# A change to a kernel

A Trainium2 kernel in Tile. Each change is traced through the code before it is run; then its result is given, and at the end why.

## The inputs

The reference program's inputs, by name, type and shape:

~~~text
L0_attn_a_x: float32 [16, 256, 128]
L0_attn_a_Wq: float32 [128, 128]
L0_attn_a_bq: float32 [128]
L0_attn_a_Wk: float32 [128, 128]
L0_attn_a_bk: float32 [128]
L0_attn_a_Wv: float32 [128, 128]
L0_attn_a_bv: float32 [128]
L0_attn_b_w_tor: float32 [128, 128]
L0_attn_b_b_tor: float32 [128]
L0_attn_b_in_proj_w: float32 [384, 128]
L0_attn_b_in_proj_b: float32 [384]
L0_attn_b_out_w: float32 [128, 128]
L0_attn_b_out_b: float32 [128]
L0_ffn_Wr: float32 [128, 8]
L0_ffn_Wg: float32 [8, 128, 512]
L0_ffn_Wu: float32 [8, 128, 512]
L0_ffn_Wd: float32 [8, 512, 128]
~~~

## The kernel

This version passes the check below. Parts that the changes do not touch are left out, as marked.

~~~python
import math
from contextlib import ExitStack
import numpy as np
import concourse.bass as bass
import concourse.tile as tile
from concourse import mybir
from concourse._compat import with_exitstack
F32 = mybir.dt.float32
I32 = mybir.dt.int32
SP = mybir.EngineType.SP
SYNC = mybir.DependencyInfo(mybir.DependencyClass.Sync, mybir.DependencyReason.DATA)
AF = mybir.ActivationFunctionType
ALU = mybir.AluOpType
AX = mybir.AxisListType
PSUM = bass.MemoryType.PSUM
P = 128
S, T, C = 16, 256, 128
H, D = 16, 8
BS = 64
NE, HID = 8, 512
NHC = HID // P
NQ = T // BS
NG = S // 2
TQ = NG * P
CH = 512
NTOK = NQ * TQ
TOP = 2
TT = 256
LISTED = 2
def full(n):
    return (TOP * n * TQ - (NE - 1) * TT) // TT
ALL = (TOP * NTOK + (NE - 1) * TT) // TT
LISTS = [full(LISTED)] + [full(n) - full(n - 1) for n in range(LISTED + 1, NQ)]
LISTS.append(ALL - sum(LISTS))
KMAX = max(LISTS)
READY = [sum(LISTS[:-1]) + NE - 1] * LISTED
READY += [(TOP * n * TQ + NE * (TT - 1)) // TT for n in range(LISTED + 1, NQ + 1)]
NJ = NTOK // TT
RW = 132
EPS = 1e-5
SCALE = float(np.float32(1.0 / math.sqrt(D)))
RW_SCALE = 0.5 / math.sqrt(12)
NEG = -1e30
K_ID, K_HM, K_PM, K_M4, K_BIAS, K_DESC = 0, 128, 132, 148, 164, 196
K_ONE, K_TRI, K_STEP, K_LOW, K_NUM = 204, 332, 460, 476, 540
K_DEST = K_NUM + KMAX
K_PAD = K_DEST + TOP * NQ * NG
K_ROW = K_PAD + 2 * KMAX
K_FIRST = K_ROW + 2
K_END = K_FIRST + NE
B_Q, B_K, B_TOR, B_IQ, B_IK, B_IV = range(6)
def _constants():
    p = np.arange(P)[:, None]
    h = np.arange(H)[None, :]
    c = np.zeros((P, K_END), np.float32)
    c[:, K_ID : K_ID + P] = np.eye(P)
    c[:, K_HM : K_HM + 4] = (p // D) % 4 == np.arange(4)[None, :]
    c[:, K_PM : K_PM + H] = p // 64 == h % 2
    c[:, K_M4 : K_M4 + H] = p // 32 == h % 4
    eye = np.eye(S)
    band = eye + np.roll(eye, 1, axis=1) + np.roll(eye, -1, axis=1)
    pair = np.full((32, 32), NEG)
    pair[:S, :S] = band
    pair[S:, S:] = band
    c[:, K_BIAS : K_BIAS + 32] = np.tile(pair, (4, 1))
    c[:, K_DESC : K_DESC + NE] = NE - np.arange(NE)
    c[:, K_ONE : K_ONE + P] = 1.0
    c[:, K_TRI : K_TRI + P] = (p < np.arange(P)[None, :]) - 1.0
    c[:, K_STEP : K_STEP + NJ] = TT * np.arange(NJ)
    c[:, K_LOW : K_LOW + NE * NE] = np.tril(np.ones((NE, NE))).reshape(1, -1)
    c[:, K_NUM : K_NUM + KMAX] = TT * np.arange(KMAX)
    place = np.arange(NQ * NG)[None, :, None] * P + p[:, :, None]
    c[:, K_DEST : K_DEST + TOP * NQ * NG] = (TOP * place + np.arange(TOP)).reshape(P, -1)
    pad = TOP * NTOK + TT * np.arange(KMAX)[None, :, None] + 2 * p[:, :, None] + np.arange(2)
    c[:, K_PAD : K_PAD + 2 * KMAX] = pad.reshape(P, 2 * KMAX)
    c[:, K_ROW : K_ROW + 2] = 2 * p + np.arange(2)
    c[:, K_FIRST : K_FIRST + NE] = NTOK * np.arange(NE)
    return c
@with_exitstack
# ... lines 80 to 98 left out
):
    nc = tc.nc
    const = ctx.enter_context(tc.tile_pool(name="const", bufs=1))
    p1 = ctx.enter_context(tc.tile_pool(name="p1", bufs=1))
    p2 = ctx.enter_context(tc.tile_pool(name="p2", bufs=2))
    p6 = ctx.enter_context(tc.tile_pool(name="p6", bufs=6))
    p3 = ctx.enter_context(tc.tile_pool(name="p3", bufs=3))
    dram = ctx.enter_context(tc.tile_pool(name="dram", bufs=1, space=bass.MemoryType.DRAM))
    ps_gu = ctx.enter_context(tc.tile_pool(name="ps_gu", bufs=3, space=PSUM))
    ps_acc = ctx.enter_context(tc.tile_pool(name="ps_acc", bufs=1, space=PSUM))
    ps_sc = ctx.enter_context(tc.tile_pool(name="ps_sc", bufs=2, space=PSUM))
    ps_mm = ctx.enter_context(tc.tile_pool(name="ps_mm", bufs=2, space=PSUM))
    xq = [const.tile([P, NG, C], F32, name=f"xq{q}") for q in range(NQ)]
    def load_x(q, gs):
        return [
            nc.sync.dma_start(
                out=xq[q][s2 * BS : (s2 + 1) * BS, gs],
                in_=x.rearrange("(g s) t c -> s t g c", s=2)[s2, q * BS : (q + 1) * BS, gs],
            )
            for s2 in range(2)
        ]
    def load(name, src, shape, engine):
        t = const.tile(shape, F32, name=name)
        late.append(engine.dma_start(out=t, in_=src))
        return t
    late = []
# ... lines 125 to 141 left out
    ob_bc = load("ob_bc", out_b.partition_broadcast(P), [P, C], nc.sync)
    def const_of(at, n):
        return k_late[:, at - K_DESC : at - K_DESC + n]
    ident = k_sb[:, K_ID : K_ID + P]
# ... lines 146 to 148 left out
    minus_half = const.tile([P, NG], F32, name="minus_half")
    nc.gpsimd.memset(minus_half, -0.5)
    def value_tiles(name, n, mask):
        tiles = [const.tile([P, n, H, D + 1], F32, name=f"{name}{i}") for i in range(2)]
        for t in tiles:
            for j in range(n):
                nc.gpsimd.tensor_copy(t[:, j, :, D], mask)
        return tiles
# ... lines 157 to 160 left out
    ones = const_of(K_ONE, P)
    tri = const_of(K_TRI, P)
    step = const_of(K_STEP, NJ)
    low = const_of(K_LOW, NE * NE).rearrange("p (a b) -> p a b", b=NE)
    pads = const_of(K_PAD, 2 * KMAX).rearrange("p (i b) -> p i b", b=2)
    in_tile = const_of(K_ROW, 2)
    number = const_of(K_NUM, KMAX)
    first_row = const_of(K_FIRST, NE)
    no_pads = const.tile([P, 2], F32, name="no_pads")
    nc.gpsimd.memset(no_pads, 0.0)
    none_done = const.tile([P, NE], F32, name="none_done")
    nc.gpsimd.memset(none_done, 0.0)
    rows = [const.tile([P, NG, TOP, RW], F32, name=f"rows{i}") for i in range(2)]
    for t in rows:
        nc.gpsimd.memset(t[:, :, :, C + 1 : RW], 0.0)
    runs = [const.tile([P, NG + NG, NE], F32, name=f"runs{i}") for i in range(2)]
    for t in runs:
        nc.gpsimd.memset(t[:, 0:NG], 0.0)
    sorted_in = [dram.tile([NE * NTOK, RW], F32, name=f"sorted_in{i}") for i in range(2)]
    results = [dram.tile([TOP * NTOK + KMAX * TT, C], F32, name=f"results{i}") for i in range(2)]
    zero = const.tile([P, TT // P * RW], F32, name="zero")
    nc.gpsimd.memset(zero, 0.0)
    def fill(layer):
        put = nc.sync.dma_start(
            out=sorted_in[layer]
            .rearrange("(e n) r -> e (n r)", e=NE)[:, 0 : TT * RW]
            .rearrange("e (p r) -> p e r", p=P),
            in_=zero.unsqueeze(1).to_broadcast([P, NE, TT // P * RW]),
        )
        before[layer] = [put.ins]
        late.append(put)
    before, after, puts = {}, {}, {}
    for layer in range(2):
        fill(layer)
    def follow(ins, others):
        for other in others:
            tc.add_manual_dep(ins, other.name, SYNC, reason="rows by places read at run time")
    beat, att_last = [None], [None]
    arrived = [None]
    def behind_now(put):
        if beat[0] is not None:
            follow(put.ins, beat)
        return put
    def psum(name):
        return ps_mm.tile([P, 512], F32, tag="mm", name=name)
    def layernorm_t(q, halves, name, put, keep=None, own=None):
        mv = p2.tile([P, NG, 2], F32, tag="mv", name=f"mv_{name}")
        rstd = p2.tile([P, NG], F32, tag="rstd", name=f"rs_{name}")
        ln = {}
        for half in halves:
            stats = p2.tile([P, 4, 6], F32, tag="stats", name=f"st_{name}_{half}")
# ... lines 212 to 218 left out
            veps = p2.tile([P, 4], F32, tag="veps", name=f"ve_{name}_{half}")
# ... lines 220 to 222 left out
        for half in halves:
            if keep is None:
                ln[half] = p2.tile([P, 4, C], F32, tag="ln", name=f"ln_{name}_{half}")
# ... lines 226 to 239 left out
        for half in halves:
# ... lines 241 to 248 left out
            yield
    def add_row(q, half, row):
        xs = xq[q][:, 4 * half : 4 * half + 4]
        nc.gpsimd.tensor_tensor(xs, xs, row.unsqueeze(1).to_broadcast([P, 4, C]), ALU.add)
    q_scale = const.tile([P, 4], F32, name="q_scale")
# ... lines 254 to 259 left out
    for col in (B_Q, B_IQ):
        q_bias[col] = const.tile([P, 4], F32, name=f"q_bias{col}")
        nc.vector.tensor_scalar(q_bias[col], q_scale, b_sb[:, col : col + 1], None, ALU.mult)
    def queries(qT, src, w, col, name):
        pq = psum(f"q_{name}")
        nc.tensor.matmul(pq, lhsT=w, rhs=src, start=True, stop=True)
        for r in range(4):
            nc.scalar.activation(
                qT[:, :, r, :], pq.rearrange("p (a k) -> p a k", k=qT.shape[3]),
                AF.Identity, bias=q_bias[col][:, r : r + 1], scale=q_scale[:, r : r + 1],
            )
    def keys(kx, src, w, col, name):
        pk = psum(f"k_{name}")
        nc.tensor.matmul(pk, lhsT=w, rhs=src, start=True, stop=True)
        kT = p2.tile([P, CH], F32, tag="kT", name=f"kT_{name}")
        nc.scalar.activation(kT, pk, AF.Identity, bias=b_sb[:, col : col + 1])
        yield
        for j in range(4):
            behind_now(nc.vector.tensor_scalar(kx[:, j, :], kT, head_masks[j], None, ALU.mult))
    def spread(t, pt, n):
        k = P // n
        return (
            t, pt.rearrange("p (a k) -> p a k", k=k).unsqueeze(2).to_broadcast([P, CH // k, n, k])
        )
    def values(vt, src, g, n, w, name):
        pv = psum(f"v_{name}")
        for a in range(n):
# ... lines 287 to 298 left out
    def divided(o, name):
        o = o.rearrange("p (h d) -> p h d", d=D + 1)
        rec = p2.tile([P, H], F32, tag="rec", name=f"rec_{name}")
        nc.vector.reciprocal(rec, o[:, :, D])
        att = p2.tile([P, H, D], F32, tag="att", name=f"att_{name}")
        att_last[0] = nc.vector.tensor_tensor(
            att, o[:, :, 0:D], rec.unsqueeze(2).to_broadcast([P, H, D]), ALU.mult
        ).ins
        return att.rearrange("p h d -> p (h d)")
    ready = {}
    def prepare_a(q, half):
        n = f"A{q}_{half}"
        lnT = p2.tile([P, CH // BS, 2, BS], F32, tag="src", name=f"lnT_{n}")
        qT = p2.tile([P, CH // BS, 4, BS], F32, tag="qT", name=f"q_{n}")
        kx = p2.tile([P, 4, CH], F32, tag="kx", name=f"k_{n}")
        def put(_, pt):
            nc.scalar.copy(*spread(lnT, pt, 2))
        yield from layernorm_t(q, [half], n, put, own=lambda half: add_row(q, half, bv_bc))
        yield from keys(kx, lnT[:, :, 0], wk_sb, B_K, n)
        queries(qT, lnT[:, :, 0], wq_sb, B_Q, n)
        ready[q, half] = lnT, qT, kx
        yield
    def attention_a(q, half):
        lnT, qT, kx = ready.pop((q, half))
        for g in range(4 * half, 4 * half + 4):
# ... lines 324 to 327 left out
            ex = p2.tile([P, 2, 8, BS], F32, tag="ex", name=f"ex_{n}")
            for b in range(2):
                sc = ps_sc.tile([P, 512], F32, tag="sc", name=f"sc_{n}_{b}")
# ... lines 331 to 339 left out
                mx = p3.tile([P, 16], F32, tag="mx", name=f"mx_{n}_{b}")
# ... lines 341 to 347 left out
            eT = p2.tile([P, 2, 4, P], F32, tag="eT", name=f"eT_{n}")
# ... lines 349 to 371 left out
    def normal_b(q):
        lnT = p1.tile([P, BS, S], F32, tag="lnT", name=f"lnB_{q}")
        def put(half, pt):
            nc.scalar.copy(
                lnT.rearrange("c t s -> c s t")[:, 8 * half : 8 * half + 8, :],
                pt.rearrange("c (s t) -> c s t", t=BS),
            )
        yield from layernorm_t(
            q, range(2), f"B{q}", put, own=lambda half: add_row(q, half, ob_bc)
        )
        ready[q] = lnT.rearrange("c t s -> c (t s)")
    def prepare_b(q, half):
        n = f"B{q}_{half}"
        xt = p2.tile([P, CH // 32, 4, 32], F32, tag="src", name=f"xt_{n}")
        qT = p2.tile([P, CH // 32, 4, 32], F32, tag="qT", name=f"q_{n}")
        kx = p2.tile([P, 4, CH], F32, tag="kx", name=f"k_{n}")
        px = psum(f"xt_{n}")
        nc.tensor.matmul(
            px, lhsT=wt_sb, rhs=ready[q][:, half * CH : (half + 1) * CH], start=True, stop=True
        )
        nc.scalar.activation(
            *spread(xt, px, 4), AF.Identity, bias=b_sb[:, B_TOR : B_TOR + 1]
        )
        yield
        yield from keys(kx, xt[:, :, 0], wi_sb[:, P : 2 * P], B_IK, n)
        queries(qT, xt[:, :, 0], wi_sb[:, 0:P], B_IQ, n)
        ready[q, half] = xt, qT, kx
        yield
    outs = {}
    def attention_b(q, half):
        xt, qT, kx = ready.pop((q, half))
        if half == 0:
            outs[q] = p1.tile([P, S, BS], F32, tag="oT", name=f"oT_{q}")
        oT = outs[q]
        def turn(g, att):
            pot = psum(f"ot_B{q}_{g}")
            nc.tensor.transpose(pot[:, 0:P], att, ident)
            nc.scalar.activation(
                oT.rearrange("c s t -> c t s")[:, 8 * g : 8 * g + 8, :],
                pot[:, 0:P].rearrange("c (t s) -> c t s", s=S),
                AF.Identity, bias=b_sb[:, B_IV : B_IV + 1],
            )
        pending = None
        for dg in range(2 * half, 2 * half + 2):
# ... lines 416 to 419 left out
            ex = p2.tile([P, 2, H, 32], F32, tag="ex", name=f"ex_B{q}_{dg}")
            for gg in range(2):
                g = 2 * dg + gg
                n = f"B{q}_{dg}_{gg}"
                sc = ps_sc.tile([P, 512], F32, tag="sc", name=f"sc_{n}")
# ... lines 425 to 432 left out
                sb = p2.tile([P, H, 32], F32, tag="sb", name=f"sb_{n}")
# ... lines 434 to 438 left out
                mx = p3.tile([P, 16], F32, tag="mx", name=f"mx_{n}")
# ... lines 440 to 445 left out
            for gg in range(2):
# ... lines 447 to 455 left out
                eT = p2.tile([P, 2, 4, P], F32, tag="eT", name=f"eT_{n}")
# ... lines 457 to 476 left out
    def finish_b(q):
        oT = outs.pop(q)
        for half in range(2):
            py = psum(f"y_B{q}_{half}")
            for i in range(4):
                s0 = 2 * (4 * half + i)
                nc.tensor.matmul(
                    py[:, i * P : (i + 1) * P],
                    lhsT=oT[:, s0 : s0 + 2, :].rearrange("c s t -> c (s t)"),
                    rhs=wo_sb, start=True, stop=True,
                )
            xs = xq[q][:, 4 * half : 4 * half + 4, :].rearrange("p g c -> p (g c)")
            nc.vector.tensor_tensor(xs, py, xs, ALU.add)
    tables, ends, dones = {}, {}, {}
    def router(layer, q):
        n = f"F{layer}_{q}"
        row = rows[q % 2]
        pl = psum(f"lg_{n}")
        lnT = p1.tile([P, TQ], F32, tag="lnF", name=f"ln_{n}")
        def put(half, pt):
            nc.scalar.copy(lnT[:, half * CH : (half + 1) * CH], pt)
        def keep(g):
            return row[:, g, 0, 0:C]
# ... lines 500 to 506 left out
        at = K_DEST + q * TOP * NG
# ... lines 508 to 512 left out
        lg = p1.tile([P, NG, NE], F32, tag="lg", name=f"lgs_{n}")
        behind_now(nc.vector.tensor_copy(lg.rearrange("p g e -> p (g e)"), pl[:, 0 : NG * NE]))
        def wide(t):
            return t.unsqueeze(2).to_broadcast([P, NG, NE])
        hots = p1.tile([P, TOP, NG, NE], F32, tag="hots", name=f"hots_{n}")
        def largest(values, i):
            top = p1.tile([P, NG], F32, tag=f"top{i}", name=f"top{i}_{n}")
            nc.vector.tensor_reduce(top, values, AX.X, ALU.max)
            hot = hots[:, i]
            nc.vector.tensor_tensor(hot, values, wide(top), ALU.is_equal)
            nc.vector.tensor_tensor(
                hot, hot, desc.unsqueeze(1).to_broadcast([P, NG, NE]), ALU.mult
            )
            first = p1.tile([P, NG], F32, tag=f"first{i}", name=f"first{i}_{n}")
            nc.vector.tensor_reduce(first, hot, AX.X, ALU.max)
            nc.vector.tensor_tensor(hot, hot, wide(first), ALU.is_equal)
            return top, hot
        v1, hot1 = largest(lg, 0)
        rest = p1.tile([P, NG, NE], F32, tag="rest", name=f"rest_{n}")
# ... lines 532 to 534 left out
        ratio = p1.tile([P, NG], F32, tag="ratio", name=f"ratio_{n}")
        behind_now(nc.vector.tensor_tensor(ratio, v2, v1, ALU.subtract))
        nc.scalar.activation(ratio, ratio, AF.Exp)
        first, last = runs
        nc.vector.tensor_tensor(first[:, NG:], hot1, hot2, ALU.add)
        taken = p1.tile([P, NG, NE], F32, tag="taken", name=f"taken_{n}")
# ... lines 541 to 548 left out
        w1 = p1.tile([P, NG], F32, tag="w1", name=f"w1_{n}")
# ... lines 550 to 568 left out
        ends[layer, q] = p2.tile([P, NE], F32, tag=f"end{q}", name=f"end_{n}")
        behind_now(nc.vector.tensor_tensor(ends[layer, q], start, pn[:, 0:NE], ALU.add))
        place = p1.tile([P, NG, NE], F32, tag="place", name=f"place_{n}")
# ... lines 572 to 578 left out
        pos = p1.tile([P, TOP, NG], F32, tag="pos", name=f"pos_{n}")
        nc.vector.tensor_reduce(pos, hots, AX.X, ALU.add)
        pos_i = p2.tile([P, TOP, NG], I32, tag="pos_i", name=f"pos_i_{n}")
# ... lines 582 to 599 left out
    def tile_tables(layer, li):
        K, last = LISTS[li], li == len(LISTS) - 1
        C, V = li + 1, (li + 1) * NE
        end = ends[layer, LISTED - 1 + li]
        def small(name, shape, dtype=F32):
            return p1.tile(shape, dtype, tag=f"tab_{name}", name=f"{name}_{layer}_{li}")
        def by_tile(name):
            t = small(name, [P, KMAX * (len(LISTS) * NE - 1)])
            return t[:, 0 : K * (V - 1)].rearrange("p (k v) -> p k v", v=V - 1)
        def each(t):
            return t.unsqueeze(1).to_broadcast([P, C, NE])
        bound = small("bound", [P, 1 + len(LISTS), NE])
        upper = bound[:, 1 : 1 + C]
        done = none_done if li == 0 else dones[layer, li - 1]
        count = small("count", [P, len(LISTS) + 1, NE])
# ... lines 615 to 619 left out
        if not last:
            n = C + 1
            nc.vector.tensor_scalar(count[:, C], count[:, C - 1], float(1 - TT), None, ALU.add)
        over = small("over", [P, (len(LISTS) + 1) * NE, NJ])[:, 0 : n * NE]
        nc.vector.tensor_tensor(
            over,
            count[:, 0:n].rearrange("p c e -> p (c e)").unsqueeze(2).to_broadcast(
                [P, n * NE, NJ]
            ),
            step.unsqueeze(1).to_broadcast([P, n * NE, NJ]), ALU.is_gt,
        )
        whole = small("whole", [P, len(LISTS) + 1, NE])
# ... lines 632 to 635 left out
        nc.vector.tensor_scalar(whole[:, 0:n], whole[:, 0:n], float(TT), None, ALU.mult)
        if not last:
            nc.vector.tensor_tensor(whole[:, 0:C], whole[:, 0:C], each(whole[:, C]), ALU.min)
        nc.vector.tensor_tensor(upper, whole[:, 0:C], each(done), ALU.max)
# ... lines 640 to 653 left out
        base = small("base", [P, len(LISTS), NE])[:, 0:C]
        nc.vector.tensor_tensor(base, upto[:, 0:C], tiles, ALU.subtract)
        at = small("at", [P, 3, len(LISTS), NE])
# ... lines 657 to 659 left out
        if last:
            nc.vector.scalar_tensor_tensor(
                at[:, 1, 0:C], each(end), float(-TT), each(first_row), ALU.add, ALU.max
            )
            nc.vector.tensor_copy(at[:, 2, 0:C], each(end))
        else:
            dones[layer, li] = p2.tile([P, NE], F32, tag="done", name=f"done_{layer}_{li}")
            nc.vector.tensor_scalar(base, base, -1.0, float(K * TT), ALU.mult, ALU.add)
# ... lines 668 to 673 left out
        past = by_tile("past")
        flat = upto.rearrange("p c e -> p (c e)")
        nc.vector.tensor_tensor(
            past, number[:, 0:K].unsqueeze(2).to_broadcast([P, K, V - 1]),
            flat[:, 0 : V - 1].unsqueeze(1).to_broadcast([P, K, V - 1]), ALU.is_ge,
        )
        work = by_tile("work")
# ... lines 681 to 686 left out
        found = small("found", [P, 3, KMAX])[:, :, 0:K]
# ... lines 688 to 693 left out
        row = found[:, 0]
        nc.vector.tensor_tensor(row, row, number[:, 0:K], ALU.add)
# ... lines 696 to 708 left out
        tab_i = p2.tile([1, 2, KMAX], I32, tag=f"tab_i{last}", name=f"tab_i_{layer}_{li}")
        nc.vector.tensor_copy(tab_i[:, :, 0:K], tab)
        behind = None
        if last:
            nc.vector.tensor_tensor(row, row, start, ALU.subtract)
            nc.vector.tensor_tensor(found[:, 2], found[:, 2], start, ALU.subtract)
            behind = p2.tile([P, K, 2], F32, tag="behind", name=f"behind_{layer}")
            here = in_tile.unsqueeze(1).to_broadcast([P, K, 2])
            other = small("other", [P, K, 2])
            nc.vector.tensor_tensor(
                behind, here, row.unsqueeze(2).to_broadcast([P, K, 2]), ALU.is_lt
            )
            nc.vector.tensor_tensor(
                other, here, found[:, 2].unsqueeze(2).to_broadcast([P, K, 2]), ALU.is_ge
            )
# ... lines 724 to 727 left out
    def experts(layer):
        def fetch(li, i):
            n = f"{layer}_{li}_{i}"
            t = p3.tile([P, 2, RW], F32, tag="xin", name=f"xin_{n}")
            tab_i, behind = tables[layer, li]
            row = nc.values_load(
                tab_i[0:1, 1, i : i + 1], engines=[SP], min_val=0, max_val=NE * NTOK - TT,
                skip_runtime_bounds_check_because="no tile is behind the last expert's region",
            )
            got = nc.sync.dma_start(
                out=t.rearrange("p b r -> p (b r)"),
                in_=sorted_in[layer][bass.ds(row, TT)].rearrange("(p b) r -> p (b r)", b=2),
            )
            known = [put for q in range(LISTED + li) for put in after[layer, q]]
            assert len(known) == (LISTED + li) * TOP * NG
            key = f"rows_{layer}"
            tc.declare_no_dep(
                got.ins, group=key, keep=known, reason="rows that the list did not know"
            )
            tc.add_to_no_dep_group(key, got.ins)
            follow(got.ins, known)
            e = nc.values_load(
                tab_i[0:1, 0, i : i + 1], engines=[SP], min_val=0, max_val=NE - 1,
                skip_runtime_bounds_check_because="a count of at most NE - 1 experts",
            )
            w = p3.tile([P, 3, HID], F32, tag="w", name=f"w_{n}")
            nc.sync.dma_start(out=w[:, 0], in_=wg[bass.ds(e, 1)].rearrange("e c h -> (e c) h"))
            nc.sync.dma_start(out=w[:, 1], in_=wu[bass.ds(e, 1)].rearrange("e c h -> (e c) h"))
            nc.sync.dma_start(
                out=w[:, 2].rearrange("p (n c) -> p n c", c=C),
                in_=wd[bass.ds(e, 1)].rearrange("e (n p) c -> p (e n) c", p=P),
            )
            return t, w, no_pads if behind is None else behind[:, i]
        def turned(li, i, t):
            s = f"{layer}_{li}"
            pt = psum(f"xt_{s}_{i}")
            for b in range(2):
                nc.tensor.transpose(pt[:, b * P : (b + 1) * P], t[:, b, 0:C], ident)
            xT = p2.tile([P, TT], F32, tag="xT", name=f"xT_{s}_{i}")
            nc.scalar.copy(xT, pt[:, 0:TT])
            return xT
        def down(li, i, t, w, elsewhere, acc, pair, h):
            for j in range(2):
                hc = 2 * pair + j
                nc.tensor.matmul(
                    acc[:, 0:TT], lhsT=w[:, 2, hc * P : (hc + 1) * P],
                    rhs=h[:, j * TT : (j + 1) * TT],
                    start=(hc == 0), stop=(hc == NHC - 1),
                )
            if pair == 1:
                n = f"{layer}_{li}_{i}"
                yT = p2.tile([P, TT], F32, tag="yT", name=f"yT_{n}")
                nc.scalar.copy(yT, acc[:, 0:TT])
                py = psum(f"y_{n}")
                for b in range(2):
                    nc.tensor.transpose(
                        py[:, b * P : (b + 1) * P], yT[:, b * P : (b + 1) * P], ident
                    )
                y = p6.tile([P, 2, C], F32, tag="y", name=f"yo_{n}")
                for b in range(2):
                    nc.scalar.activation(
                        y[:, b, :], py[:, b * P : (b + 1) * P], AF.Identity,
                        scale=t[:, b, C : C + 1],
                    )
                to = p6.tile([P, 2], I32, tag="to", name=f"to_{n}")
                nc.vector.tensor_tensor(to, t[:, :, C + 1], elsewhere, ALU.max)
                for b in range(2):
                    put_row = nc.gpsimd.indirect_dma_start(
                        out=results[layer],
                        out_offset=bass.IndirectOffsetOnAxis(
                            ap=to[:, b : b + 1], axis=0
                        ),
                        in_=y[:, b, :], in_offset=None,
                    )
                    key = f"result_{layer}"
                    tc.declare_no_dep(put_row.ins, group=key, reason="rows of different places")
                    tc.add_to_no_dep_group(key, put_row.ins)
                    puts.setdefault(layer, []).append(put_row.ins)
        todo = [(li, i) for li, k in enumerate(LISTS) for i in range(k)]
        fetched = [fetch(*todo[0]), fetch(*todo[1])]
        xT = turned(*todo[0], fetched[0][0])
        pending = None
        for at, (li, i) in enumerate(todo):
            t, w, elsewhere = fetched.pop(0)
            s = f"{layer}_{li}"
            acc = ps_acc.tile([P, 512], F32, tag="acc", name=f"acc_{s}_{i}")
            for pair in range(2):
                m = f"{s}_{i}_{pair}"
                pg = ps_gu.tile([P, CH], F32, tag="gu", name=f"g_{m}")
                pu = ps_gu.tile([P, CH], F32, tag="gu", name=f"u_{m}")
                for k, p in ((0, pg), (1, pu)):
                    for j in range(2):
                        hs = slice((2 * pair + j) * P, (2 * pair + j + 1) * P)
                        nc.tensor.matmul(
                            p[:, j * TT : (j + 1) * TT], lhsT=w[:, k, hs], rhs=xT,
                            start=True, stop=True,
                        )
                th = p2.tile([P, CH], F32, tag="th", name=f"th_{m}")
                nc.scalar.activation(th, pg, AF.Tanh, scale=0.5)
                nc.vector.scalar_tensor_tensor(th, th, 1.0, pg, ALU.add, ALU.mult)
                h = p3.tile([P, CH], F32, tag="h", name=f"h_{m}")
# ... lines 829 to 831 left out
                pending = (li, i, t, w, elsewhere, acc, pair, h)
                if pair == 0 and at + 2 < len(todo):
                    fetched.append(fetch(*todo[at + 2]))
                if pair == 0 and at + 1 < len(todo):
# ... lines 836 to 840 left out
    def combine(layer, part):
        q, gs = part // 2, slice(4 * (part % 2), 4 * (part % 2) + 4)
        rows_of = slice(part * 4 * P * TOP, (part + 1) * 4 * P * TOP)
        t = p2.tile([P, 4, TOP, C], F32, tag="back", name=f"back_{layer}_{part}")
# ... lines 845 to 848 left out
        known = puts[layer][: 2 * READY[q]]
# ... lines 850 to 863 left out
    STEPS = [4 * 6, 2 * 10]
    CHOSEN = 14
    ROUTER = CHOSEN + TOP * NG + 4
    EARLY = 2 * sum(LISTS[:-1]) - 4
    BESIDE = EARLY - CHOSEN // 2 - (ROUTER - CHOSEN) // 2
    LEAD = 3
    UNITS = 2 * ALL + 1
    BEGIN = [min(2 * n + 1 + LEAD, UNITS) for n in READY]
    tiles, unit = {}, {}
    def units(layer, upto):
        while unit[layer] < upto:
            unit[layer] += 1
            next(tiles[layer])
            yield
    def run(gen):
        for _ in gen:
            pass
    def weave(main, *sides):
        taken = [0] * len(sides)
        for k, _ in enumerate(main):
            for i, (side, count, first, last) in enumerate(sides):
                while taken[i] < min(count * max(k + 1 - first, 0) // (last - first), count):
                    taken[i] += 1
                    next(side, None)
        for i, (side, count, _, _) in enumerate(sides):
            for _ in range(count - taken[i]):
                next(side, None)
    def begin_b(q):
        for part in range(2 * q, 2 * q + 2):
            combine(0, part)
            yield
        yield from normal_b(q)
        yield from prepare_b(q, 0)
    BEGIN_A, BEGIN_B = 5 + 2, 2 + 10 + 3
    AHEAD = 8
    FAST = ROUTER * 3 // 4
    FIRST = BEGIN[0] + AHEAD
    GOAL = [FIRST + (BEGIN[2] - FIRST) * (k + 1) // 3 for k in range(3)]
    GOAL += [BEGIN[2] + (UNITS - BEGIN[2]) * (k + 1) // 3 for k in range(3)]
    OWN = {5: BESIDE // 4, 6: BESIDE * 5 // 8, 7: BESIDE}
    for layer in range(2):
# ... lines 905 to 916 left out
        for hq in range(2 * NQ):
# ... lines 918 to 941 left out
            if layer == 1:
                finish_b(q)
                if q == NQ - 2:
                    weave(begin_b(q + 1), (units(1, AHEAD), AHEAD, 0, BEGIN_B))
            routing = router(layer, q)
        for k, _ in enumerate(routing):
# ... lines 948 to 952 left out
        for part in range(2 * q, 2 * q + 2):
            combine(1, part)
def kernel(**inputs):
# ... lines 956 to 980 left out
    for name, v in arrays.items():
        v = np.ascontiguousarray(v)
        in_map[f"in_{name}"] = v
        args.append(
            nc.dram_tensor(f"in_{name}", v.shape, F32, kind="ExternalInput").ap()
        )
    args.append(nc.dram_tensor("out_x", (S, T, C), F32, kind="ExternalOutput").ap())
# ... lines 988 to 992 left out
~~~

## The check

Each version is built for the chip and then run in the instruction-level simulator with its race detector on. The run must end, and the outputs must be finite and agree with the reference within bounds. A version can fail by a data race, a semaphore race, a deadlock, NaN or inf, wrong values, a read of memory that it has not written, or a refusal by the build. The simulator fills memory that was never written with NaN and refuses most reads of bytes that still belong to an earlier tile. Tile gives a tile its slot at its first write; tiles of one tag take their slots in the order in which the code first writes them, while other ready work may be reordered; a deadlock over slots is found when the kernel is built. The race detector takes semaphore waits and drains, with what follows from them, as order. Queue order serves between TensorE's matmuls and transposes, except in the row-tile case below; on another engine it does not order a compute instruction's write after an earlier compute instruction's read, whatever the distance. It also counts as data races, when nothing orders them, two engines on one PSUM bank and 32-partition quadrant, reads included; two matmuls from different row tiles of one tiling mode into one bank and quadrant; and two Pool instructions in which different Q7 cores both read or both write the same 16 partitions, the cores being counted from each operand's start partition. A wait on an engine's compute instruction covers its earlier compute instructions. Most reads of SBUF or PSUM bytes last written under another tensor's name are refused, padding included.

## Change 1, to the kernel above

~~~diff
--- before.py
+++ after.py
@@ -26,16 +26,20 @@
 NTOK = NQ * TQ
 TOP = 2
 TT = 256
+TS = P
 LISTED = 2
 def full(n):
     return (TOP * n * TQ - (NE - 1) * TT) // TT
-ALL = (TOP * NTOK + (NE - 1) * TT) // TT
+UNITS = (TOP * NTOK + (NE - 1) * TS) // TS
 LISTS = [full(LISTED)] + [full(n) - full(n - 1) for n in range(LISTED + 1, NQ)]
-LISTS.append(ALL - sum(LISTS))
+LISTS.append(UNITS - sum(LISTS) * (TT // TS))
+SIZES = [TT] * (len(LISTS) - 1) + [TS]
 KMAX = max(LISTS)
-READY = [sum(LISTS[:-1]) + NE - 1] * LISTED
-READY += [(TOP * n * TQ + NE * (TT - 1)) // TT for n in range(LISTED + 1, NQ + 1)]
-NJ = NTOK // TT
+LARGE = sum(LISTS[:-1]) * (TT // TS)
+READY = [LARGE + (NE - 1) * (TT // TS)] * LISTED
+READY += [(TOP * n * TQ + NE * (TS - 1)) // TS for n in range(LISTED + 1, NQ + 1)]
+AHEAD = 3
+NJ = NTOK // TS
 RW = 132
 EPS = 1e-5
 SCALE = float(np.float32(1.0 / math.sqrt(D)))
@@ -45,8 +49,8 @@
 K_ONE, K_TRI, K_STEP, K_LOW, K_NUM = 204, 332, 460, 476, 540
 K_DEST = K_NUM + KMAX
 K_PAD = K_DEST + TOP * NQ * NG
-K_ROW = K_PAD + 2 * KMAX
-K_FIRST = K_ROW + 2
+K_ROW = K_PAD + KMAX
+K_FIRST = K_ROW + 1
 K_END = K_FIRST + NE
 B_Q, B_K, B_TOR, B_IQ, B_IK, B_IV = range(6)
 def _constants():
@@ -66,14 +70,13 @@
     c[:, K_DESC : K_DESC + NE] = NE - np.arange(NE)
     c[:, K_ONE : K_ONE + P] = 1.0
     c[:, K_TRI : K_TRI + P] = (p < np.arange(P)[None, :]) - 1.0
-    c[:, K_STEP : K_STEP + NJ] = TT * np.arange(NJ)
+    c[:, K_STEP : K_STEP + NJ] = TS * np.arange(NJ)
     c[:, K_LOW : K_LOW + NE * NE] = np.tril(np.ones((NE, NE))).reshape(1, -1)
-    c[:, K_NUM : K_NUM + KMAX] = TT * np.arange(KMAX)
+    c[:, K_NUM : K_NUM + KMAX] = TS * np.arange(KMAX)
     place = np.arange(NQ * NG)[None, :, None] * P + p[:, :, None]
     c[:, K_DEST : K_DEST + TOP * NQ * NG] = (TOP * place + np.arange(TOP)).reshape(P, -1)
-    pad = TOP * NTOK + TT * np.arange(KMAX)[None, :, None] + 2 * p[:, :, None] + np.arange(2)
-    c[:, K_PAD : K_PAD + 2 * KMAX] = pad.reshape(P, 2 * KMAX)
-    c[:, K_ROW : K_ROW + 2] = 2 * p + np.arange(2)
+    c[:, K_PAD : K_PAD + KMAX] = TOP * NTOK + TS * np.arange(KMAX)[None, :] + p
+    c[:, K_ROW : K_ROW + 1] = p
     c[:, K_FIRST : K_FIRST + NE] = NTOK * np.arange(NE)
     return c
 @with_exitstack
@@ -103,6 +106,7 @@
     p2 = ctx.enter_context(tc.tile_pool(name="p2", bufs=2))
     p6 = ctx.enter_context(tc.tile_pool(name="p6", bufs=6))
     p3 = ctx.enter_context(tc.tile_pool(name="p3", bufs=3))
+    p_in = ctx.enter_context(tc.tile_pool(name="p_in", bufs=2 + AHEAD))
     dram = ctx.enter_context(tc.tile_pool(name="dram", bufs=1, space=bass.MemoryType.DRAM))
     ps_gu = ctx.enter_context(tc.tile_pool(name="ps_gu", bufs=3, space=PSUM))
     ps_acc = ctx.enter_context(tc.tile_pool(name="ps_acc", bufs=1, space=PSUM))
@@ -160,38 +164,47 @@
     vb = value_tiles("vb", 4, mask_b)
     ones = const_of(K_ONE, P)
     tri = const_of(K_TRI, P)
-    step = const_of(K_STEP, NJ)
     low = const_of(K_LOW, NE * NE).rearrange("p (a b) -> p a b", b=NE)
-    pads = const_of(K_PAD, 2 * KMAX).rearrange("p (i b) -> p i b", b=2)
-    in_tile = const_of(K_ROW, 2)
-    number = const_of(K_NUM, KMAX)
+    pads = const_of(K_PAD, KMAX)
+    in_tile = const_of(K_ROW, 1)
     first_row = const_of(K_FIRST, NE)
     no_pads = const.tile([P, 2], F32, name="no_pads")
     nc.gpsimd.memset(no_pads, 0.0)
     none_done = const.tile([P, NE], F32, name="none_done")
     nc.gpsimd.memset(none_done, 0.0)
-    rows = [const.tile([P, NG, TOP, RW], F32, name=f"rows{i}") for i in range(2)]
-    for t in rows:
-        nc.gpsimd.memset(t[:, :, :, C + 1 : RW], 0.0)
+    row = const.tile([P, NG, TOP, RW], F32, name="rows")
+    nc.gpsimd.memset(row[:, :, :, C + 1 : RW], 0.0)
     runs = [const.tile([P, NG + NG, NE], F32, name=f"runs{i}") for i in range(2)]
     for t in runs:
         nc.gpsimd.memset(t[:, 0:NG], 0.0)
     sorted_in = [dram.tile([NE * NTOK, RW], F32, name=f"sorted_in{i}") for i in range(2)]
-    results = [dram.tile([TOP * NTOK + KMAX * TT, C], F32, name=f"results{i}") for i in range(2)]
-    zero = const.tile([P, TT // P * RW], F32, name="zero")
+    results = [dram.tile([TOP * NTOK + KMAX * TS, C], F32, name=f"results{i}") for i in range(2)]
+    w_all = dram.tile([NE, P, 3 * HID], F32, name="w_all")
+    zero = const.tile([P, RW], F32, name="zero")
     nc.gpsimd.memset(zero, 0.0)
     def fill(layer):
         put = nc.sync.dma_start(
             out=sorted_in[layer]
-            .rearrange("(e n) r -> e (n r)", e=NE)[:, 0 : TT * RW]
+            .rearrange("(e n) r -> e (n r)", e=NE)[:, 0 : TS * RW]
             .rearrange("e (p r) -> p e r", p=P),
-            in_=zero.unsqueeze(1).to_broadcast([P, NE, TT // P * RW]),
+            in_=zero.unsqueeze(1).to_broadcast([P, NE, RW]),
         )
         before[layer] = [put.ins]
         late.append(put)
     before, after, puts = {}, {}, {}
     for layer in range(2):
         fill(layer)
+    for i, src in enumerate((wg, wu)):
+        late.append(
+            nc.sync.dma_start(out=w_all[:, :, i * HID : (i + 1) * HID], in_=src)
+        )
+    for n in range(NHC):
+        late.append(
+            nc.sync.dma_start(
+                out=w_all[:, :, 2 * HID + n * C : 2 * HID + (n + 1) * C],
+                in_=wd[:, n * P : (n + 1) * P, :],
+            )
+        )
     def follow(ins, others):
         for other in others:
             tc.add_manual_dep(ins, other.name, SYNC, reason="rows by places read at run time")
@@ -490,7 +503,6 @@
     tables, ends, dones = {}, {}, {}
     def router(layer, q):
         n = f"F{layer}_{q}"
-        row = rows[q % 2]
         pl = psum(f"lg_{n}")
         lnT = p1.tile([P, TQ], F32, tag="lnF", name=f"ln_{n}")
         def put(half, pt):
@@ -598,14 +610,16 @@
             if next(listing, listing) is None:
                 yield
     def tile_tables(layer, li):
-        K, last = LISTS[li], li == len(LISTS) - 1
+        K, size, last = LISTS[li], SIZES[li], li == len(LISTS) - 1
         C, V = li + 1, (li + 1) * NE
         end = ends[layer, LISTED - 1 + li]
         def small(name, shape, dtype=F32):
             return p1.tile(shape, dtype, tag=f"tab_{name}", name=f"{name}_{layer}_{li}")
-        def by_tile(name):
-            t = small(name, [P, KMAX * (len(LISTS) * NE - 1)])
-            return t[:, 0 : K * (V - 1)].rearrange("p (k v) -> p k v", v=V - 1)
+        def table(name, n, v):
+            t = small(name, [P, max(KMAX, NJ) * len(LISTS) * NE])
+            return t[:, 0 : n * v].rearrange("p (n v) -> p n v", v=v)
+        def steps(at, n):
+            return const_of(at, n * size // TS).rearrange("p (n b) -> p n b", b=size // TS)[:, :, 0]
         def each(t):
             return t.unsqueeze(1).to_broadcast([P, C, NE])
         bound = small("bound", [P, 1 + len(LISTS), NE])
@@ -619,21 +633,22 @@
         n = C
         if not last:
             n = C + 1
-            nc.vector.tensor_scalar(count[:, C], count[:, C - 1], float(1 - TT), None, ALU.add)
-        over = small("over", [P, (len(LISTS) + 1) * NE, NJ])[:, 0 : n * NE]
+            nc.vector.tensor_scalar(count[:, C], count[:, C - 1], float(1 - size), None, ALU.add)
+        nj = NTOK // size
+        over = table("work", n * NE, nj)
         nc.vector.tensor_tensor(
             over,
             count[:, 0:n].rearrange("p c e -> p (c e)").unsqueeze(2).to_broadcast(
-                [P, n * NE, NJ]
+                [P, n * NE, nj]
             ),
-            step.unsqueeze(1).to_broadcast([P, n * NE, NJ]), ALU.is_gt,
+            steps(K_STEP, nj).unsqueeze(1).to_broadcast([P, n * NE, nj]), ALU.is_gt,
         )
         whole = small("whole", [P, len(LISTS) + 1, NE])
         nc.vector.tensor_reduce(
             whole[:, 0:n].rearrange("p c e -> p (c e)"), over, AX.X, ALU.add
         )
         behind_now(nc.vector.tensor_copy(bound[:, 0], done))
-        nc.vector.tensor_scalar(whole[:, 0:n], whole[:, 0:n], float(TT), None, ALU.mult)
+        nc.vector.tensor_scalar(whole[:, 0:n], whole[:, 0:n], float(size), None, ALU.mult)
         if not last:
             nc.vector.tensor_tensor(whole[:, 0:C], whole[:, 0:C], each(whole[:, C]), ALU.min)
         nc.vector.tensor_tensor(upper, whole[:, 0:C], each(done), ALU.max)
@@ -659,25 +674,25 @@
         yield
         if last:
             nc.vector.scalar_tensor_tensor(
-                at[:, 1, 0:C], each(end), float(-TT), each(first_row), ALU.add, ALU.max
+                at[:, 1, 0:C], each(end), float(-size), each(first_row), ALU.add, ALU.max
             )
             nc.vector.tensor_copy(at[:, 2, 0:C], each(end))
         else:
             dones[layer, li] = p2.tile([P, NE], F32, tag="done", name=f"done_{layer}_{li}")
-            nc.vector.tensor_scalar(base, base, -1.0, float(K * TT), ALU.mult, ALU.add)
+            nc.vector.tensor_scalar(base, base, -1.0, float(K * size), ALU.mult, ALU.add)
             nc.vector.tensor_scalar(base, base, 0.0, None, ALU.max)
             nc.vector.tensor_tensor(base, base, tiles, ALU.min)
             taken = done
             for c in range(C):
                 nc.vector.tensor_tensor(dones[layer, li], taken, base[:, c], ALU.add)
                 taken = dones[layer, li]
-        past = by_tile("past")
+        past = table("past", K, V - 1)
         flat = upto.rearrange("p c e -> p (c e)")
         nc.vector.tensor_tensor(
-            past, number[:, 0:K].unsqueeze(2).to_broadcast([P, K, V - 1]),
+            past, steps(K_NUM, K).unsqueeze(2).to_broadcast([P, K, V - 1]),
             flat[:, 0 : V - 1].unsqueeze(1).to_broadcast([P, K, V - 1]), ALU.is_ge,
         )
-        work = by_tile("work")
+        work = table("work", K, V - 1)
         rise = small("rise", [P, 3, len(LISTS) * NE - 1])[:, :, 0 : V - 1]
         n = 3 if last else 1
         flat = at.rearrange("p i c e -> p i (c e)")
@@ -692,7 +707,7 @@
             nc.vector.tensor_reduce(found[:, i], work, AX.X, ALU.add)
             nc.vector.tensor_scalar(found[:, i], found[:, i], flat[:, i, 0:1], None, ALU.add)
         row = found[:, 0]
-        nc.vector.tensor_tensor(row, row, number[:, 0:K], ALU.add)
+        nc.vector.tensor_tensor(row, row, steps(K_NUM, K), ALU.add)
         tab = small("tab", [1, 2, KMAX])[:, :, 0:K]
         nc.vector.tensor_reduce(tab[:, 0], past[0:1], AX.X, ALU.add)
         for c in range(1, C):
@@ -712,15 +727,11 @@
         if last:
             nc.vector.tensor_tensor(row, row, start, ALU.subtract)
             nc.vector.tensor_tensor(found[:, 2], found[:, 2], start, ALU.subtract)
-            behind = p2.tile([P, K, 2], F32, tag="behind", name=f"behind_{layer}")
-            here = in_tile.unsqueeze(1).to_broadcast([P, K, 2])
-            other = small("other", [P, K, 2])
-            nc.vector.tensor_tensor(
-                behind, here, row.unsqueeze(2).to_broadcast([P, K, 2]), ALU.is_lt
-            )
-            nc.vector.tensor_tensor(
-                other, here, found[:, 2].unsqueeze(2).to_broadcast([P, K, 2]), ALU.is_ge
-            )
+            behind = p2.tile([P, K], F32, tag="behind", name=f"behind_{layer}")
+            here = in_tile.to_broadcast([P, K])
+            other = small("other", [P, K])
+            nc.vector.tensor_tensor(behind, here, row, ALU.is_lt)
+            nc.vector.tensor_tensor(other, here, found[:, 2], ALU.is_ge)
             nc.vector.tensor_tensor(behind, behind, other, ALU.max)
             nc.vector.tensor_tensor(behind, behind, pads, ALU.mult)
         tables[layer, li] = tab_i, behind
@@ -728,15 +739,16 @@
     def experts(layer):
         def fetch(li, i):
             n = f"{layer}_{li}_{i}"
-            t = p3.tile([P, 2, RW], F32, tag="xin", name=f"xin_{n}")
+            size = SIZES[li]
+            t = p_in.tile([P, TT // P, RW], F32, tag="xin", name=f"xin_{n}")
             tab_i, behind = tables[layer, li]
             row = nc.values_load(
-                tab_i[0:1, 1, i : i + 1], engines=[SP], min_val=0, max_val=NE * NTOK - TT,
+                tab_i[0:1, 1, i : i + 1], engines=[SP], min_val=0, max_val=NE * NTOK - size,
                 skip_runtime_bounds_check_because="no tile is behind the last expert's region",
             )
             got = nc.sync.dma_start(
-                out=t.rearrange("p b r -> p (b r)"),
-                in_=sorted_in[layer][bass.ds(row, TT)].rearrange("(p b) r -> p (b r)", b=2),
+                out=t[:, 0 : size // P].rearrange("p b r -> p (b r)"),
+                in_=sorted_in[layer][bass.ds(row, size)].rearrange("(p b) r -> p (b r)", p=P),
             )
             known = [put for q in range(LISTED + li) for put in after[layer, q]]
             assert len(known) == (LISTED + li) * TOP * NG
@@ -750,48 +762,50 @@
                 tab_i[0:1, 0, i : i + 1], engines=[SP], min_val=0, max_val=NE - 1,
                 skip_runtime_bounds_check_because="a count of at most NE - 1 experts",
             )
-            w = p3.tile([P, 3, HID], F32, tag="w", name=f"w_{n}")
-            nc.sync.dma_start(out=w[:, 0], in_=wg[bass.ds(e, 1)].rearrange("e c h -> (e c) h"))
-            nc.sync.dma_start(out=w[:, 1], in_=wu[bass.ds(e, 1)].rearrange("e c h -> (e c) h"))
+            w = p_in.tile([P, 3, HID], F32, tag="w", name=f"w_{n}")
             nc.sync.dma_start(
-                out=w[:, 2].rearrange("p (n c) -> p n c", c=C),
-                in_=wd[bass.ds(e, 1)].rearrange("e (n p) c -> p (e n) c", p=P),
-            )
-            return t, w, no_pads if behind is None else behind[:, i]
+                out=w.rearrange("p i h -> p (i h)"),
+                in_=w_all[bass.ds(e, 1)].rearrange("e p h -> (e p) h"),
+            )
+            return t, w, no_pads if behind is None else behind[:, i : i + 1]
         def turned(li, i, t):
             s = f"{layer}_{li}"
+            size = SIZES[li]
             pt = psum(f"xt_{s}_{i}")
-            for b in range(2):
+            for b in range(size // P):
                 nc.tensor.transpose(pt[:, b * P : (b + 1) * P], t[:, b, 0:C], ident)
             xT = p2.tile([P, TT], F32, tag="xT", name=f"xT_{s}_{i}")
-            nc.scalar.copy(xT, pt[:, 0:TT])
+            nc.scalar.copy(xT[:, 0:size], pt[:, 0:size])
             return xT
-        def down(li, i, t, w, elsewhere, acc, pair, h):
-            for j in range(2):
-                hc = 2 * pair + j
+        def down(li, i, t, w, elsewhere, acc, hcs, h):
+            size = SIZES[li]
+            for j, hc in enumerate(hcs):
                 nc.tensor.matmul(
-                    acc[:, 0:TT], lhsT=w[:, 2, hc * P : (hc + 1) * P],
-                    rhs=h[:, j * TT : (j + 1) * TT],
+                    acc[:, 0:size], lhsT=w[:, 2, hc * P : (hc + 1) * P],
+                    rhs=h[:, j * size : (j + 1) * size],
                     start=(hc == 0), stop=(hc == NHC - 1),
                 )
-            if pair == 1:
+            if hcs[-1] == NHC - 1:
                 n = f"{layer}_{li}_{i}"
                 yT = p2.tile([P, TT], F32, tag="yT", name=f"yT_{n}")
-                nc.scalar.copy(yT, acc[:, 0:TT])
+                nc.scalar.copy(yT[:, 0:size], acc[:, 0:size])
                 py = psum(f"y_{n}")
-                for b in range(2):
+                bs = range(size // P)
+                for b in bs:
                     nc.tensor.transpose(
                         py[:, b * P : (b + 1) * P], yT[:, b * P : (b + 1) * P], ident
                     )
-                y = p6.tile([P, 2, C], F32, tag="y", name=f"yo_{n}")
-                for b in range(2):
+                y = p6.tile([P, TT // P, C], F32, tag="y", name=f"yo_{n}")
+                for b in bs:
                     nc.scalar.activation(
                         y[:, b, :], py[:, b * P : (b + 1) * P], AF.Identity,
                         scale=t[:, b, C : C + 1],
                     )
-                to = p6.tile([P, 2], I32, tag="to", name=f"to_{n}")
-                nc.vector.tensor_tensor(to, t[:, :, C + 1], elsewhere, ALU.max)
-                for b in range(2):
+                to = p6.tile([P, TT // P], I32, tag="to", name=f"to_{n}")
+                nc.vector.tensor_tensor(
+                    to[:, 0 : len(bs)], t[:, 0 : len(bs), C + 1], elsewhere, ALU.max
+                )
+                for b in bs:
                     put_row = nc.gpsimd.indirect_dma_start(
                         out=results[layer],
                         out_offset=bass.IndirectOffsetOnAxis(
@@ -804,22 +818,29 @@
                     tc.add_to_no_dep_group(key, put_row.ins)
                     puts.setdefault(layer, []).append(put_row.ins)
         todo = [(li, i) for li, k in enumerate(LISTS) for i in range(k)]
-        fetched = [fetch(*todo[0]), fetch(*todo[1])]
-        xT = turned(*todo[0], fetched[0][0])
+        fetched = []
+        begun = 0
         pending = None
         for at, (li, i) in enumerate(todo):
+            size = SIZES[li]
+            n = CH // size
+            s = f"{layer}_{li}"
+            if at == 0:
+                fetched += [fetch(*todo[0]), fetch(*todo[1])]
+                begun = 2
+                xT = turned(*todo[0], fetched[0][0])
             t, w, elsewhere = fetched.pop(0)
-            s = f"{layer}_{li}"
             acc = ps_acc.tile([P, 512], F32, tag="acc", name=f"acc_{s}_{i}")
-            for pair in range(2):
-                m = f"{s}_{i}_{pair}"
+            for part in range(NHC // n):
+                m = f"{s}_{i}_{part}"
+                hcs = range(n * part, n * part + n)
                 pg = ps_gu.tile([P, CH], F32, tag="gu", name=f"g_{m}")
                 pu = ps_gu.tile([P, CH], F32, tag="gu", name=f"u_{m}")
                 for k, p in ((0, pg), (1, pu)):
-                    for j in range(2):
-                        hs = slice((2 * pair + j) * P, (2 * pair + j + 1) * P)
+                    for j, hc in enumerate(hcs):
                         nc.tensor.matmul(
-                            p[:, j * TT : (j + 1) * TT], lhsT=w[:, k, hs], rhs=xT,
+                            p[:, j * size : (j + 1) * size],
+                            lhsT=w[:, k, hc * P : (hc + 1) * P], rhs=xT[:, 0:size],
                             start=True, stop=True,
                         )
                 th = p2.tile([P, CH], F32, tag="th", name=f"th_{m}")
@@ -829,10 +850,12 @@
                 beat[0] = nc.vector.tensor_tensor(h, th, pu, ALU.mult).ins
                 if pending is not None:
                     down(*pending)
-                pending = (li, i, t, w, elsewhere, acc, pair, h)
-                if pair == 0 and at + 2 < len(todo):
-                    fetched.append(fetch(*todo[at + 2]))
-                if pair == 0 and at + 1 < len(todo):
+                pending = (li, i, t, w, elsewhere, acc, hcs, h)
+                wanted = at + 2 if size == TT else min(begun + 1, at + AHEAD)
+                while begun < len(todo) and part == 0 and begun <= wanted:
+                    fetched.append(fetch(*todo[begun]))
+                    begun += 1
+                if part == 0 and at + 1 < len(todo):
                     xT_next = turned(*todo[at + 1], fetched[0][0])
                 yield
             xT = xT_next
@@ -846,7 +869,7 @@
             out=t.rearrange("p g k c -> p g (k c)"),
             in_=results[layer][rows_of].rearrange("(g p k) c -> p g (k c)", p=P, k=TOP),
         )
-        known = puts[layer][: 2 * READY[q]]
+        known = puts[layer][: READY[q]]
         key = f"result_{layer}"
         tc.declare_no_dep(got.ins, group=key, keep=known, reason="rows of tiles done before")
         tc.add_to_no_dep_group(key, got.ins)
@@ -864,11 +887,11 @@
     STEPS = [4 * 6, 2 * 10]
     CHOSEN = 14
     ROUTER = CHOSEN + TOP * NG + 4
-    EARLY = 2 * sum(LISTS[:-1]) - 4
+    EARLY = LARGE - 4
     BESIDE = EARLY - CHOSEN // 2 - (ROUTER - CHOSEN) // 2
     LEAD = 3
-    UNITS = 2 * ALL + 1
-    BEGIN = [min(2 * n + 1 + LEAD, UNITS) for n in READY]
+    STEPPED = UNITS + 1
+    BEGIN = [min(n + 1 + LEAD, STEPPED) for n in READY]
     tiles, unit = {}, {}
     def units(layer, upto):
         while unit[layer] < upto:
@@ -895,11 +918,11 @@
         yield from normal_b(q)
         yield from prepare_b(q, 0)
     BEGIN_A, BEGIN_B = 5 + 2, 2 + 10 + 3
-    AHEAD = 8
+    ALONE = 8
     FAST = ROUTER * 3 // 4
-    FIRST = BEGIN[0] + AHEAD
+    FIRST = BEGIN[0] + ALONE
     GOAL = [FIRST + (BEGIN[2] - FIRST) * (k + 1) // 3 for k in range(3)]
-    GOAL += [BEGIN[2] + (UNITS - BEGIN[2]) * (k + 1) // 3 for k in range(3)]
+    GOAL += [BEGIN[2] + (STEPPED - BEGIN[2]) * (k + 1) // 3 for k in range(3)]
     OWN = {5: BESIDE // 4, 6: BESIDE * 5 // 8, 7: BESIDE}
     for layer in range(2):
         tiles[layer], unit[layer] = experts(layer), 0
@@ -942,7 +965,7 @@
             if layer == 1:
                 finish_b(q)
                 if q == NQ - 2:
-                    weave(begin_b(q + 1), (units(1, AHEAD), AHEAD, 0, BEGIN_B))
+                    weave(begin_b(q + 1), (units(1, ALONE), ALONE, 0, BEGIN_B))
             routing = router(layer, q)
         for k, _ in enumerate(routing):
             if unit[layer] < EARLY and k % 2:
~~~

### Trace

1. The diff in order.
   - Header: adds `TS = P`, `UNITS`, `SIZES`, `LARGE` and `AHEAD = 3`. It changes `LISTS`, `READY` and `NJ`.
   - Columns: `K_ROW` and `K_FIRST` are moved. The line `K_ONE, K_TRI, K_STEP, K_LOW, K_NUM = 204, 332, 460, 476, 540` stays as context.
   - `_constants`: step, number, pad and row constants are now in units of `TS`.
   - Pools and tiles: new pool `p_in` with 5 slots for `xin` and `w`; a single `row` tile; smaller `zero` and `results`; new DRAM tile `w_all` with six load DMAs.
   - `tile_tables`: helpers `table` and `steps`; `over` now shares tag `work`; `behind` is `[P, K]`.
   - `experts`: size per list, one weight DMA, new look-ahead, a variable number of hidden chunks per part.
   - `combine` and the schedule: counts are in units of 128 rows.

2. Numbers. NTOK = 4096 and TQ = 1024. full(2) = (4096 - 1792)//256 = 9 and full(3) = 17. UNITS = (8192 + 896)//128 = 71. LISTS = [9, 8, 71 - 34 = 37], KMAX = 37, SIZES = [256, 256, 128]. LARGE = 34, READY = [48, 48, 55, 71] and NJ = 32. The old values were lists [9, 8, 22], READY [24, 24, 31, 39] and NJ = 16.

3. Is the constant layout still disjoint?
   - `K_NUM` = 540 is followed by `K_DEST` = 577, `K_PAD` = 641, `K_ROW` = 678 and `K_FIRST` = 679, with widths 37, 64, 37, 1 and 8. These fit.
   - `K_STEP` = 460 with `c[:, K_STEP : K_STEP + NJ] = TS * np.arange(NJ)` now fills columns 460 to 491.
   - The following line `c[:, K_LOW : K_LOW + NE * NE] = np.tril(...)` fills 476 to 539. Columns 476 to 491 thus hold the first two rows of the triangle: 1,0,0,0,0,0,0,0,1,1,0,0,0,0,0,0.
   - Before the change NJ = 16 ended exactly at 476. Step entries 16 to 31 are now 0 or 1 in place of 2048 to 3968.

4. Does anyone read those columns as steps? `steps(K_STEP, nj)` takes `n * size // TS` columns.
   - List 0: size 256 and nj = 16, so 32 columns, and every second one is kept: 460, 462, ..., 490. The values are 0, 256, ..., 1792, then 1,0,0,0,1,0,0,0.
   - List 2: nj = 32 with stride 1, values 0, 128, ..., 1920, then the sixteen triangle entries.
   - The bad entries are therefore read in every list.

5. Effect for list 0 of layer 0. `over` is count > step, and its sum times 256 is `whole`.
   - With 4096 choices over eight experts, a typical count is 512. `count[:, C]` is count - 255 = 257, which exceeds 0 and 256, so the intended sum is 2.
   - The eight tail entries are at most 1 and all are exceeded, so the sum is 10 and `whole` = 2560. `whole[:, 0]` likewise becomes 2560, and the `min` between them leaves 2560. `upper` = max(2560, 0).
   - The formation of `count` and of `upto` is partly left out. The printed subtraction, compare, reduce and max give an expert's full tiles plus eight.

6. Follow it into `found`. `past` compares number k*256, at most 8*256 = 2048, with the running sum. If expert 0 ends at 2560, all nine tiles of list 0 belong to expert 0 and begin at rows 0, 256, ..., 2048. The last covers rows 2048 to 2303.
   - After q = 0 and 1 an expert has at most 2048 rows, and each token names it at most once, so rows 2048 to 2303 cannot yet have been written from the routers this list knows.
   - With about 512 rows, even tile 3 (768 to 1023) is empty. `fill` covers only the first `TS` = 128 rows of each region.
   - No `min` in the printed lines pulls the bound back.

7. What does the fetch do with them? The row stays inside max_val = 32768 - 256, so no bound is broken. `got` copies `sorted_in[layer][bass.ds(row, size)]` into `xin`; untouched DRAM holds the NaN fill. `turned` transposes the fetched rows, and `scale=t[:, b, C : C + 1]` reads them too. Both `to` entries come from column `C + 1`.

8. Other consequences of the same fault. The experts after 0 are starved, so genuine choices never reach `results`, and `combine` reads rows nobody wrote, again NaN. Fetches depend only on `known` puts while over-long tiles reach rows that routers 2 and 3 scatter later under a declared no-dep, so a race is possible. It needs the later scatter, while the NaN is in the tile when it is fetched.

9. Slots. `xin` and `w` have 5. In the small list `wanted = min(begun + 1, at + AHEAD)` holds tiles at to at+3, plus the pending at-1, which makes five. At at = 17, begun = 19 and wanted = 20, so tiles 19 and 20 are fetched. At at = 18, tile 21 is fetched and reuses the slot of tile 16, whose `down` came at 17. That closes.

10. Weights. `w_all[:, :, i*HID...]` from `wg` and `wu` is [8, 128, 512]. The `wd` parts fill 1024 to 1535 in four pieces of 128. One read of `(e p) h` gives [128, 1536], matching `w`. The Trainium skill's DMA page says one queue does not order a read after a write. The DRAM tile's own name is used for both, with no no-dep declaration, so the dependency is tracked.

11. Small tile parts. At size 128, n = 4 and the matmuls fill 4*128 = 512 columns of one bank. `down` starts at hc = 0 and stops at hc = 3. `transpose` and `to` touch one block. `elsewhere` is [P,1] there and `no_pads` [P,2] in large lists, so shapes match. Steps per layer are 34 + 37 + 1 = 72 = `STEPPED`. Puts are two per large tile and one per small, which agrees with `puts[layer][: READY[q]]`.

12. The single `row` tile adds only a tracked wait between routers. The space change is mixed: two more slots each of 6144 and 1056 bytes against a removed `rows` of 8448 and `over`. The total cannot be formed from the printed lines.

13. Weighing. The overlap of step entries 16 to 31 with the triangle is certain and corrupts the first table already. Its first effect is tiles placed over never-written rows of `sorted_in`, so NaN is expected at the fetch. A refusal as an unwritten read, a race with later scatters, or finite wrong values rank behind it. The forecast is failure by NaN.

Verdict before the run: it produces NaN or inf (chance of passing: 3 in 100).

### Result

The version produced NaN or inf.

~~~text
NonfiniteError: sorted_in0_153 has 1848 nan elements, 5.46875%
~~~

## Trying a fix

Steps 3 to 7 found it: `K_LOW` at 476 overwrites step entries 16 to 31. The message fits a large tile of `sorted_in0`: 1848 NaN is 14 rows of `RW` = 132, and 5.46875% of 256 * 132 = 33792, so the tile passed its expert's rows.

~~~diff
--- before.py
+++ after.py
@@ -47,5 +47,7 @@
 NEG = -1e30
 K_ID, K_HM, K_PM, K_M4, K_BIAS, K_DESC = 0, 128, 132, 148, 164, 196
-K_ONE, K_TRI, K_STEP, K_LOW, K_NUM = 204, 332, 460, 476, 540
+K_ONE, K_TRI, K_STEP = 204, 332, 460
+K_LOW = K_STEP + NJ
+K_NUM = K_LOW + NE * NE
 K_DEST = K_NUM + KMAX
 K_PAD = K_DEST + TOP * NQ * NG
~~~

With NJ = 32, `K_LOW` becomes 492 and `K_NUM` 556, so all steps and the triangle survive, and bounds again count only filled tiles. The constants grow by 16 columns, 64 bytes per partition. Left-out slices likely use the names. The remaining risk is a fault that the NaN hid in the small tiles, the `READY` counts or the single `row` tile; the printed arithmetic for these closes. Chance of passing: 77 in 100.

The patched version passed the check.

The pass confirms that clearing the overlap cures the fault; the patched version was not run on a chip. Nothing of the change is given up, for 64 more bytes per partition. Moving the step block behind `K_FIRST` would serve too. "bounds again count only filled tiles" is false for the last list, which has no `count[:, C]` floor and also counts partly filled tiles. That the left-out slices use the names was a guess.

## Why change 1 failed

A packed constant block must not reach past the next block's start column, because a later assignment in `_constants` silently replaces what it overlaps. The rule comes from numpy slicing and from starts fixed as literals. Before the change `NJ` = 16 made the step block end exactly at `K_LOW`. On a chip (not run) the same table would give tiles of the first list to the wrong rows, so results would very likely be harmed; only the NaN fill is the simulator's.

The trace in hindsight. The forecast was right, by the real cause: steps 3 to 6 decided it, and 7 named the fetch as where NaN enters. Step 9 is false at "plus the pending at-1, which makes five": `down(*pending)` for at-1 is issued and `pending` reassigned before the fetch, so tiles at to at+3 are held, four. Step 5 rested on left-out lines for `count` and `upto`, and on an assumed 512 rows. Step 8 overreaches with "genuine choices never reach `results`", a guess, since no list was traced to its end. Its possible race comes from the same overlap; the patched version's thresholds are right, so that cause is absent there. The pass settles the slots and space doubts, and the `w_all` doubt for the simulator only.

To carry over. When a change enlarges a count that sets the width of a block in a packed constant tile, recompute every start column after it, including hard-coded ones on unchanged lines, and check which block is written last.
